# Two-layer graph attention with mean-gated merged expert MLP and residual output

A Trainium2 kernel in raw Bass, and a series of changes to it. Each change is traced through the code, then its result is given.

`edge_pass` walks `T` edge tiles of 128 destination-sorted edges (`T` = 79 at the checked size), cut by `group_sizes` into groups of `G` and the two groups of `LAST`. GpSimd gathers rows into the 18 slots of `ring`, multiplies half of `z` by `att` and adds `w2` into `w1` by accumulating DMA, one DMA per pair of tiles and one for the last tile alone. TensorE transposes and multiplies the root rows, ScalarE copies transposes, takes exponentials and scales rows by their shares in `weigh`, and VectorE forms logits, group softmax shares and the running sums in `acc`, which the sync engine stores. Each engine runs its own unrolled loop, its steps placed at build time by fixed distances or by tables such as `weigh_at`. Only semaphores such as `leaky`, `shares`, `weighted`, `w_added`, `summed` and `stored` order the engines, so a wait must never depend on work queued behind it.

## The inputs

The reference program's inputs, by name, type and shape:

~~~text
x: float32 [20000, 512]
src: int32 [10000]
dst: int32 [10000]
L0_gnn_Wl0: float32 [512, 512]
L0_gnn_bl0: float32 [512]
L0_gnn_Wr0: float32 [512, 512]
L0_gnn_br0: float32 [512]
L0_gnn_att0: float32 [4, 128]
L0_gnn_bias0: float32 [512]
L0_gnn_Wl1: float32 [512, 512]
L0_gnn_bl1: float32 [512]
L0_gnn_Wr1: float32 [512, 512]
L0_gnn_br1: float32 [512]
L0_gnn_att1: float32 [4, 128]
L0_gnn_bias1: float32 [512]
L0_ffn_gfc1_w: float32 [512, 512]
L0_ffn_gfc1_b: float32 [512]
L0_ffn_gfc2_w: float32 [8, 512]
L0_ffn_gfc2_b: float32 [8]
L0_ffn_W1: float32 [32, 512]
L0_ffn_b1: float32 [32]
L0_ffn_W2: float32 [512, 32]
L0_ffn_b2: float32 [512]
L0_ffn_ln_g: float32 [512]
L0_ffn_ln_b: float32 [512]
L0_ffn_tv_W1: float32 [8, 32, 512]
L0_ffn_tv_b1: float32 [8, 32]
L0_ffn_tv_W2: float32 [8, 512, 32]
L0_ffn_tv_b2: float32 [8, 512]
L0_ffn_tv_ln_g: float32 [8, 512]
L0_ffn_tv_ln_b: float32 [8, 512]
~~~

## The kernel

This version passes the check below. Parts that the changes do not touch are left out, as marked.

~~~python
import numpy as np
from contextlib import ExitStack
import concourse.bass as bass
from concourse import mybir
F32 = mybir.dt.float32
F32R = mybir.dt.float32r
BF16 = mybir.dt.bfloat16
I32 = mybir.dt.int32
U32 = mybir.dt.uint32
ALU = mybir.AluOpType
ACT = mybir.ActivationFunctionType
AX = mybir.AxisListType
P = 128
D = 512
H = 4
C = D // H
KC = D // P
F = 32
FS = 3 * F + 2
NE = 8
SLOPE = 0.2
EPS = 1e-5
MERGE = 0.03
BIG = 1e30
SKIP = 32768.0
G = 9
LAST = (4, 3)
CATCH = 30
LEAD = 7
R = 18
OWN, SRC = 0, 1
XR = 8
TR = 4
DR = 5
MR = 8
AR = 6
WR = 6
ZR = 3
GT = 4
GX = 9
OR = 6
FY = 8
VR = 12
def pipeline(n, steps):
    for k in range(-max(a for _, a in steps), n):
        for step, ahead in steps:
            if 0 <= k + ahead < n:
                step(k + ahead)
def need(eng, sem, value):
    if value > 0:
        eng.wait_ge(sem, value)
def chunks(ap):
    return ap.rearrange("p (c n) -> p c n", c=KC)
# ... lines 54 to 64 left out
        def _(pool):
            for q in semaphores:
                pool.sem_clear(q)
def group(nc, c, name, products, **rings):
    s = {p: c.enter_context(nc.semaphore(f"{name}_{p}")) for p in products.split()}
    for p, n in rings.items():
        s[p] = [c.enter_context(nc.semaphore(f"{name}_{p}{u}")) for u in range(n)]
    c.callback(lambda: clear(nc, [q for v in s.values() for q in (v if type(v) is list else [v])]))
    return s
def build(nc, x, xT, xT_rest, src, dst, w, out):
    N, E = x.shape[0], src.shape[0]
# ... lines 76 to 79 left out
    T = e_tiles
    W = T + len(group_sizes(T))
    ctx = ExitStack()
    def sb(name, shape, dt=F32):
        return ctx.enter_context(nc.sbuf_tensor(name, shape, dt))
    rows = [nc.dram_tensor(f"rows{l}", [N, 2, D], F32, kind="Internal") for l in range(2)]
    touched = [nc.dram_tensor(f"touched{l}", [P * T, D], F32, kind="Internal") for l in range(2)]
    ordered = nc.dram_tensor("ordered", [P * T + T, 2], I32, kind="Internal")
    trails = [nc.dram_tensor(f"trails{l}", [P, 2 * H], F32, kind="Internal") for l in range(2)]
    nT_table = nc.dram_tensor("nT_table", [-(-n_tiles // GT), P, KC, GT * P], F32, kind="Internal")
    with ctx:
# ... lines 91 to 99 left out
        g["gathered"] = [ctx.enter_context(nc.semaphore(f"gathered{u}")) for u in range(R)]
        g["gathered_before"] = [0] * R
        g["w_added"] = [ctx.enter_context(nc.semaphore(f"w_added{u}")) for u in range(WR // 2)]
        for k in ("pads_stored", "dst_all_loaded", "scattered", "window_loaded", "row_fetched", "join_stored"):
            g[k] = ctx.enter_context(nc.semaphore(k))
        g["banks"] = [ctx.enter_context(nc.psum_tensor(f"bank{i}", [P, D], F32)) for i in range(8)]
        with ExitStack() as gnn:
            def sb(name, shape, dt=F32):
                return gnn.enter_context(nc.sbuf_tensor(name, shape, dt))
# ... lines 109 to 123 left out
        with ExitStack() as c:
            def sb(name, shape, dt=F32):
                return c.enter_context(nc.sbuf_tensor(name, shape, dt))
# ... lines 127 to 135 left out
def transform_first(nc, g):
# ... lines 137 to 142 left out
    A = n_tiles
# ... lines 144 to 146 left out
    HIST, RANK = 2, 48
    hist_tiles = -(-e_tiles // HIST)
    OFFSETS = hist_tiles + 2
    DERIVE = RANK + e_tiles + 10
# ... lines 151 to 158 left out
    with ExitStack() as c:
        def sb(name, shape, dt=F32):
            return c.enter_context(nc.sbuf_tensor(name, shape, dt))
# ... lines 162 to 197 left out
        def _(sp):
            sp.dma_start(wl[:, :, :], weight_view(w["Wl0"])).then_inc(s["wl_loaded"], 16)
            def load(t):
                r, u = size(t), t % XR
                need(sp, s["normed"], t - XR + 1)
                sp.dma_start(xin[0:r, u, :], x[t * P:t * P + r, :]).then_inc(s["loaded"][u], 16)
            def load_T(t):
                r, u = size(t), t % TR
                need(sp, s["low"], t - TR + 1)
                if t < n_full:
                    sp.dma_start(xTin[:, u, :, :], xT[t, :, :, :]).then_inc(s["loaded_T"][u], 16)
                else:
                    sp.dma_start(xTin[:, u, :, 0:r], xT_rest[:, :, :]).then_inc(s["loaded_T"][u], 16)
            def store(t):
                r, u = size(t), t % DR
                sp.wait_ge(s["normed"], t + 1)
                sp.wait_ge(s["left"], t + 1)
                sp.dma_start(table[t * P:t * P + r, :, :], row[0:r, u, :, :]).then_inc(s["stored"][u], 16)
            pipeline(n_tiles, [(load, 9), (load_T, 8), (store, 0)])
            for u in range(DR):
                sp.wait_ge(s["stored"][u], 16 * len(range(u, n_tiles, DR)))
# ... lines 219 to 301 left out
        def _(dve):
            linked = 0
            def link(ins):
                nonlocal linked
                linked += 1
                ins.then_inc(s["chain"], 1)
                dve.wait_ge(s["chain"], linked)
# ... lines 309 to 356 left out
            def one_hots(t):
                if t < hist_tiles:
                    a, b = t * HIST, min(t * HIST + HIST, e_tiles)
                    dve.tensor_tensor(of_lo[:, a:b, :], count[:, 0:P].unsqueeze(1).to_broadcast([P, b - a, P]),
                                      lo_f[:, a:b].unsqueeze(2).to_broadcast([P, b - a, P]), ALU.is_equal)
# ... lines 362 to 379 left out
            def rank(t):
                i = t - RANK
                if not 0 <= i < e_tiles:
                    return
                j, side, step = edge_tile(i), i % 2, i // 2
                r = e_size(j)
                all_dst = dst_all[0:r, j:e_full * P:e_full] if j < e_full else dst_rest[0:r, :]
# ... lines 387 to 391 left out
                dve.scalar_tensor_tensor(junk[0:r, :], psV[side][0:r, :], 1.0, of_hi[0:r, j, :], ALU.mult, ALU.mult,
                                         accum_out=val[0:r, j:j + 1]).then_inc(s["valued"], 1)
                dve.tensor_tensor(offset[:, side, (step + 1) % 2, :], offset[:, side, step % 2, :], psJ[side], ALU.add).then_inc(s["running"], 1)
                dve.wait_ge(s["counted"], i + 1)
                dve.wait_ge(s["valued"], i + 1)
                dve.tensor_tensor(place[0:r, j:j + 1], val[0:r, j:j + 1], dup[0:r, j:j + 1], ALU.add).then_inc(s["placed"], 1)
            def derive(t):
# ... lines 399 to 402 left out
                W = T + len(group_sizes(T))
# ... lines 404 to 407 left out
                link(dve.tensor_copy(dest[:, :], window[:, :, 0]))
                link(dve.tensor_scalar(g["dst_row"][:, :], dest[:, 1:T + 1], float(N - 1), None, ALU.min))
                dve.tensor_copy(tail[:, :], dest[:, T:T + 1].to_broadcast([P, P])).then_inc(s["tail_spread"], 1)
                dve.tensor_tensor(unlike[:, :], dest[:, 1:T + 1], dest[:, 2:T + 2], ALU.not_equal)
# ... lines 412 to 414 left out
                dve.tensor_tensor_scan(inside[:, :], same[:, :], same[:, :], 1.0, ALU.mult, ALU.mult)
                a, at = 0, 0
                for n in group_sizes(T):
                    part = heads(same_w[:, a:a + H * (n + 1)])
                    dve.memset(part[:, :, 1:2], 1.0)
                    last = dve.tensor_copy(part[:, :, 2:], same[:, at + 1:at + n].unsqueeze(1).to_broadcast([P, H, n - 1]))
                    a, at = a + H * (n + 1), at + n
                link(last)
                link(dve.tensor_scalar(gap_w[:, 0:H * W], same_w[:, :], -1.0, BIG, ALU.add, ALU.mult))
# ... lines 424 to 433 left out
                link(dve.tensor_scalar(g["joins"][:, :], g["joins"][:, :], -1.0, BIG, ALU.add, ALU.mult))
            pipeline(n_tiles, [(measure, 5), (low, 3), (invert, 3), (left, 1), (one_hots, 1), (offsets, 1), (rank, 3), (derive, 0)])
        @block.tensor
        def _(pe):
# ... lines 438 to 448 left out
            def histogram(t):
                if t >= hist_tiles:
                    return
                pe.wait_ge(s["one_hots"], t + 1)
                for j in range(t * HIST, min(t * HIST + HIST, e_tiles)):
                    r = e_size(j)
                    last = pe.matmul(psH[j >= half], of_lo[0:r, j, :], of_hi[0:r, j, :], start=(j in (0, half)),
# ... lines 456 to 473 left out
            def look_up(t):
                i = t - RANK
                if 0 <= i < e_tiles:
                    j, side, step = edge_tile(i), i % 2, i // 2
                    r = e_size(j)
                    pe.wait_ge(s["digit_copied"], i + 1)
                    pe.wait_ge(s["running"], i + 1)
                    pe.matmul(psV[side][0:r, :], lo_T[:, side, 0:r], offset[:, side, step % 2, :], start=True, stop=True)
                    pe.matmul(psJ[side], of_lo[0:r, j, :], of_hi[0:r, j, :], start=True, stop=True).then_inc(s["looked_up"], 1)
            def tails_across(t):
                if t == DERIVE:
                    pe.wait_ge(s["tail_spread"], 1)
                    pe.transpose(psO[:, 0:P], tail[:, :], ident[:, :]).then_inc(s["tail_row"], 1)
            pipeline(n_tiles, [(digits_across, 6), (look_up, 4), (multiply, 2), (histogram, 0), (offset_sums, 0), (tails_across, 0)])
def edge_pass(nc, layer, g):
    T, w = g["T"], g["w"]
# ... lines 490 to 502 left out
    NC, W = len(sizes), T + len(sizes)
# ... lines 504 to 507 left out
    def columns(buf, i):
        a, b = span(i)
        return heads(buf[:, a:b])
# ... lines 511 to 513 left out
    def back(buf, a, b):
        return buf[:, a:b][:, ::-1]
    def share_of(buf, side, t, h):
        i = group_of[t]
        q = span(i)[0] + h * (sizes[i] + 1) + 1 + t - first[i]
        return buf[:, side, q:q + 1]
    def is_last(t):
        return t == T - 1 or group_of[t + 1] != group_of[t]
    weigh_at = []
    for t in range(T):
        i = group_of[t]
        ready = first[i] + sizes[i] + 1
        weigh_at.append(max(ready, weigh_at[-1] + (0 if t % 2 and t > T - CATCH else 1)) if t else ready)
    added_at = [weigh_at[min(t | 1, T - 1)] + 1 for t in range(T)]
    sum_at = [added_at[t] + 1 + t % 2 for t in range(T)]
    steps = sum_at[-1] + 1
    def due(k, at):
        return [t for t in range(T) if at[t] == k]
    with ExitStack() as c:
        def sb(name, shape, dt=F32):
            return c.enter_context(nc.sbuf_tensor(f"{name}_e{layer}", shape, dt))
        ring = sb("ring", [P, R, 3, D])
        nT = sb("nT", [P, 2, KC, P])
        z = sb("z", [P, ZR, 2, D])
        w1, w2 = sb("w1", [P, WR, D]), sb("w2", [P, WR, D])
        acc = sb("acc", [P, AR, D])
        root_bias = sb("root_bias", [33, D], F32R)
        lg = sb("lg", [P, 2, H * W])
        top, total = sb("top", [P, H * W]), sb("total", [P, H * W])
        peak, inv = (sb(k, [P, H * (top_size + 1)]) for k in ("peak", "inv"))
# ... lines 544 to 550 left out
        share, weigh_s = heads(z[:, 1, 0, :]), heads(z[:, 1, 1, :])
        share_T = heads(z[:, 2, 0, :])
        picked = nT[:, :, :, :].rearrange("p b c n -> p (b c n)")[:, 0:2 * H * T].rearrange("p (a h t) -> p a h t", a=2, h=H)
        s = group(nc, c, f"e{layer}", "w_loaded w_high w_low b_loaded chain ready transposed featT root z leaky product product_own logit "
                  "bottom exps shares weighted summed trail_set trail_stored others_loaded "
                  "share_exps share_sums share_in share_T share_copied shared joined cleared",
                  stored=AR)
        got, got0 = g["gathered"], list(g["gathered_before"])
        w_added, w0 = g["w_added"], [layer * 16 * len(range(2 * u, T, WR)) for u in range(WR // 2)]
        for t in range(T):
            g["gathered_before"][t % R] += 32
        block = c.enter_context(nc.Block(no_gpsimd_drain=True))
        late = [t for t in range(T) if sum_at[t] >= T]
        @block.sync
        def _(sp):
            for q in (0, 32):
                sp.dma_start(brow[q:q + 1, 0, :], as_row(w[f"br{layer}"])).then_inc(s["b_loaded"], 16)
                sp.dma_start(brow[q:q + 1, 1, :], as_row(w[f"bias{layer}"])).then_inc(s["b_loaded"], 16)
            sp.dma_start(raw, weight_view(w[following])).then_inc(s["w_loaded"], 16)
            def store(t):
                u = t % AR
                sp.wait_ge(s["summed"], t + 1)
                sp.dma_start(places[:, t, :], acc[:, u, :]).then_inc(s["stored"][u], 16)
            for t in range(T):
                if t == late[0]:
                    sp.wait_ge(s["trail_set"], 2)
                    sp.dma_start(trails[:, :], trail[:, :, :].rearrange("p a h -> p (a h)")).then_inc(s["trail_stored"], 16)
                if t == late[1]:
                    sp.wait_ge(s["trail_stored"], 16)
                    sp.dma_start(others.rearrange("p q a h -> p (q a h)"),
                                 bcast(trails[:, :].rearrange("q a -> (q a)"))).then_inc(s["others_loaded"], 16)
                store(t)
            sp.wait_ge(s["others_loaded"], 16)
            for u in range(AR):
                sp.wait_ge(s["stored"][u], 16 * len(range(u, T, AR)))
        @block.gpsimd
        def _(pool):
# ... lines 588 to 594 left out
            def add_own(t):
                if t % 2 == 0 and t < T - 1:
                    return
                b, n = t // 2 * 2 % WR, t % 2 + 1
                pool.wait_ge(s["weighted"], t + 1)
                pool.dma_start(w1[:, b:b + n, :], w2[:, b:b + n, :], accum_op=ALU.add).then_inc(w_added[b // 2], 16)
            def product_own(t):
                b = t % ZR
                pool.wait_ge(s["leaky"], t + 1)
                pool.tensor_tensor(z[:, b, 0, :], z[:, b, 0, :], att[:, :], ALU.mult).then_inc(s["product_own"], 1)
            for k in range(-LEAD, steps):
                if 0 <= k + 1 < T:
                    product_own(k + 1)
                for t in due(k, added_at):
                    add_own(t)
                if 0 <= k + LEAD < T:
                    gather(k + LEAD)
            pool.wait_ge(s["cleared"], 1)
            for u in range(AR):
                pool.wait_ge(s["stored"][u], 16 * len(range(u, T, AR)))
            pool.indirect_dma_start(first_row, None, touched[:, :],
                                    bass.IndirectOffsetOnAxis(g["join_row"][:, 0:1].bitcast(U32), 0),
                                    bounds_check=P * T - 1, oob_is_err=False).then_inc(g["row_fetched"], 16)
            pool.wait_ge(s["joined"], 1)
            pool.indirect_dma_start(touched[:, :], bass.IndirectOffsetOnAxis(g["join_row"][:, 0:1].bitcast(U32), 0),
                                    joined, None, bounds_check=P * T - 1, oob_is_err=False).then_inc(g["join_stored"], 16)
            pool.wait_ge(g["join_stored"], 16 * (layer + 1))
        @block.scalar
        def _(act):
            act.wait_ge(s["w_loaded"], 16)
            act.copy(whi[:, :, :], raw).then_inc(s["w_high"], 1)
            def copy_transposed(t):
                act.wait_ge(s["transposed"], t + 1)
                need(act, s["root"], t - 1)
                act.copy(nT[:, t % 2, :, :], chunks(psT[t % 2][:, :])).then_inc(s["featT"], 1)
# ... lines 630 to 636 left out
            def weigh(t):
                i, u, b = group_of[t], t % R, t % WR
                act.wait_ge(s["shares"], i + 1)
                need(act, s["summed"], t - WR + 1)
                for h in range(H):
                    act.activation(w1[:, b, h * C:(h + 1) * C], ring[:, u, 2, h * C:(h + 1) * C], ACT.Copy, scale=share_of(lg, SRC, t, h))
                for h in range(H):
                    last = act.activation(w2[:, b, h * C:(h + 1) * C], ring[:, u, 1, h * C:(h + 1) * C], ACT.Copy, scale=share_of(lg, OWN, t, h))
                last.then_inc(s["weighted"], 1)
            for k in range(-4, steps):
                if 0 <= k + 4 < T:
                    copy_transposed(k + 4)
                for t in due(k, weigh_at):
                    weigh(t)
                if 0 <= k < T:
                    exps(k)
            act.wait_ge(s["share_in"], 1)
            act.activation(share, share, ACT.Exp).then_inc(s["share_exps"], 1)
            act.activation(gain[:, :], gain[:, :], ACT.Exp).then_inc(s["share_exps"], 1)
            act.wait_ge(s["share_T"], 1)
            act.copy(share_T, heads(psW[:, :])).then_inc(s["share_copied"], 1)
        @block.vector
        def _(dve):
            linked = 0
            def link(ins):
                nonlocal linked
                linked += 1
                ins.then_inc(s["chain"], 1)
                dve.wait_ge(s["chain"], linked)
# ... lines 666 to 676 left out
            dve.tensor_tensor(wlo[:, :, :], raw, whi[:, :, :].bitcast(F32), ALU.subtract).then_inc(s["w_low"], 1)
            def pair_sums(t):
                u, b = t % R, t % ZR
                dve.wait_ge(got[u], got0[u] + 32 * (t // R + 1))
                dve.wait_ge(s["root"], t + 1)
                need(dve, s["logit"], t - ZR + 1)
                dve.tensor_tensor(z[:, b, :, :], psR[t % 2][:, :].unsqueeze(1).to_broadcast([P, 2, D]), ring[:, u, 1:3, :],
                                  ALU.add).then_inc(s["z"], 1)
            def leaky(t):
                b = t % ZR
                dve.wait_ge(s["z"], t + 1)
                dve.scalar_tensor_tensor(z[:, b, :, :], z[:, b, :, :], SLOPE, z[:, b, :, :], ALU.mult, ALU.max).then_inc(s["leaky"], 1)
            def product(t):
                b = t % ZR
                dve.wait_ge(s["leaky"], t + 1)
                dve.tensor_tensor(z[:, b, 1, :], z[:, b, 1, :], att[:, :], ALU.mult).then_inc(s["product"], 1)
            def logits(t):
                b, i = t % ZR, group_of[t]
                dve.wait_ge(s["product"], t + 1)
                dve.wait_ge(s["product_own"], t + 1)
                dve.tensor_reduce(columns2(lg, i)[:, :, :, t - first[i] + 1], z[:, b, :, :].rearrange("p a (h c) -> p a h c", h=H), AX.X,
                                  ALU.add).then_inc(s["logit"], 1)
            def peaks(t):
                if not is_last(t):
                    return
                i = group_of[t]
                at, n = first[i], sizes[i]
                a, b = span(i)
                l, m = columns2(lg, i), peak[:, 0:b - a]
                dve.wait_ge(s["logit"], t + 1)
                if i:
                    dve.tensor_scalar(l[:, SRC, :, 0], columns(top, i - 1)[:, :, sizes[i - 1]], gap[:, at:at + 1], None, ALU.add)
                link(dve.tensor_tensor(l[:, OWN, :, 1:], l[:, OWN, :, 1:], start_gap[:, at:at + n].unsqueeze(1).to_broadcast([P, H, n]),
                                       ALU.add))
                link(dve.tensor_tensor(m, lg[:, OWN, a:b], lg[:, SRC, a:b], ALU.max))
                link(dve.tensor_tensor_scan(m, gap_w[:, a:b], m, -BIG, ALU.add, ALU.max))
                link(dve.tensor_tensor_scan(back(top, a, b), back(gap_w, a + 1, b + 1), m[:, ::-1], -BIG, ALU.add, ALU.max))
                dve.tensor_tensor(lg[:, :, a:b], lg[:, :, a:b], top[:, a:b].unsqueeze(1).to_broadcast([P, 2, b - a]),
                                  ALU.subtract).then_inc(s["bottom"], 1)
            def sums_up(t):
                if not is_last(t):
                    return
# ... lines 719 to 729 left out
                dve.tensor_tensor(lg[:, :, a:b], lg[:, :, a:b], v.unsqueeze(1).to_broadcast([P, 2, b - a]),
                                  ALU.mult).then_inc(s["shares"], 1)
            def accumulate(t):
                b = t % WR
                dve.wait_ge(w_added[b // 2], w0[b // 2] + 16 * (t // WR + 1))
                need(dve, s["stored"][t % AR], 16 * (t // AR))
                if t == 0:
                    dve.tensor_copy(acc[:, 0, :], w1[:, b, :]).then_inc(s["summed"], 1)
                elif group_of[t] == group_of[t - 1]:
                    dve.wait_ge(s["summed"], t)
                    dve.scalar_tensor_tensor(acc[:, t % AR, :], acc[:, (t - 1) % AR, :], same[:, t:t + 1], w1[:, b, :],
                                             ALU.mult, ALU.add).then_inc(s["summed"], 1)
                else:
                    carried = columns2(lg, group_of[t])[:, SRC, :, 0]
                    dve.wait_ge(s["summed"], t)
                    for h in range(H):
                        last = dve.scalar_tensor_tensor(acc[:, t % AR, h * C:(h + 1) * C], acc[:, (t - 1) % AR, h * C:(h + 1) * C],
                                                        carried[:, h:h + 1], w1[:, b, h * C:(h + 1) * C], ALU.mult, ALU.add)
                    last.then_inc(s["summed"], 1)
            for k in range(-3, T):
                for step, ahead in ((leaky, 2), (logits, 1), (pair_sums, 3), (product, 2), (peaks, 1)):
                    if 0 <= k + ahead < T:
                        step(k + ahead)
                for t in due(k, sum_at):
                    accumulate(t)
                if k >= 0:
                    sums_up(k)
                if k == T - 1:
                    dve.wait_ge(s["shares"], NC)
                    dve.tensor_copy(trail[:, 0, :], columns(top, NC - 1)[:, :, sizes[-1]]).then_inc(s["trail_set"], 1)
                    dve.tensor_copy(trail[:, 1, :], columns(total, NC - 1)[:, :, sizes[-1]]).then_inc(s["trail_set"], 1)
            for i, n in enumerate(sizes):
                dve.tensor_copy(picked[:, 0, :, first[i]:first[i] + n], columns(top, i)[:, :, 1:])
                last = dve.tensor_copy(picked[:, 1, :, first[i]:first[i] + n], columns(total, i)[:, :, 1:])
            link(last)
            link(dve.tensor_tensor(picked.rearrange("p a h t -> p (a h) t"), picked.rearrange("p a h t -> p (a h) t"),
                                   first_end[:, :].unsqueeze(1).to_broadcast([P, 2 * H, T]), ALU.mult))
            link(dve.tensor_reduce(picked2[:, :, :], picked, AX.X, ALU.add))
            mine = picked2
            for t in late[:-3]:
                accumulate(t)
            dve.wait_ge(s["others_loaded"], 16)
            link(dve.tensor_tensor(share, others[:, :, 0, :].rearrange("p q h -> p h q"),
                                   g["joins"][:, :].unsqueeze(1).to_broadcast([P, H, P]), ALU.add))
            link(dve.tensor_reduce(best[:, :], share, AX.X, ALU.max))
            link(dve.tensor_tensor(best[:, :], best[:, :], mine[:, 0, :], ALU.max))
            link(dve.tensor_tensor(gain[:, :], mine[:, 0, :], best[:, :], ALU.subtract))
            dve.tensor_tensor(share, share, best[:, :].unsqueeze(2).to_broadcast([P, H, P]), ALU.subtract).then_inc(s["share_in"], 1)
            dve.wait_ge(s["share_exps"], 2)
            link(dve.tensor_tensor(weigh_s, share, others[:, :, 1, :].rearrange("p q h -> p h q"), ALU.mult))
            dve.sem_inc(s["share_sums"], 1)
            link(dve.tensor_reduce(sums[:, :], weigh_s, AX.X, ALU.add))
            link(dve.tensor_tensor(gain[:, :], gain[:, :], mine[:, 1, :], ALU.mult))
            link(dve.tensor_tensor(sums[:, :], sums[:, :], gain[:, :], ALU.add))
            link(dve.tensor_scalar(sums[:, :], sums[:, :], g["no_join"][:, 0:1], None, ALU.add))
            link(dve.reciprocal(scale4[:, :], sums[:, :]))
            link(dve.tensor_tensor(gain[:, :], gain[:, :], scale4[:, :], ALU.mult))
            for t in late[-3:]:
                accumulate(t)
            dve.wait_ge(s["summed"], T)
            dve.memset(first_row, 0.0).then_inc(s["cleared"], 1)
            dve.wait_ge(g["row_fetched"], 16 * (layer + 1))
            for h in range(H):
                last = dve.tensor_scalar(first_row[:, h * C:(h + 1) * C], first_row[:, h * C:(h + 1) * C], gain[:, h:h + 1], None,
                                         ALU.mult)
            link(last)
            dve.wait_ge(s["shared"], 1)
            for h in range(H):
                last = dve.scalar_tensor_tensor(joined[:, h * C:(h + 1) * C], psA[:, h * C:(h + 1) * C], scale4[:, h:h + 1],
                                                first_row[:, h * C:(h + 1) * C], ALU.mult, ALU.add)
            last.then_inc(s["joined"], 1)
        @block.tensor
        def _(pe):
            def transposes(t):
                u = t % R
                pe.wait_ge(got[u], got0[u] + 32 * (t // R + 1))
                need(pe, s["featT"], t - 1)
                for cc in range(KC):
                    last = pe.transpose(psT[t % 2][:, cc * P:(cc + 1) * P], ring[:, u, 0, cc * P:(cc + 1) * P], ident[:, :])
                last.then_inc(s["transposed"], 1)
            def roots(t):
                b = t % 2
                pe.wait_ge(s["featT"], t + 1)
                need(pe, s["z"], t - 1)
                for cc in range(KC):
                    pe.matmul(psR[b][:, :], nT[:, b, cc, :], wr[:, cc, :], start=(cc == 0), stop=False)
                if t == 0:
                    pe.wait_ge(s["ready"], 1)
                pe.matmul(psR[b][:, :], bias_ones[:, :], root_bias[:, :], start=False, stop=True).then_inc(s["root"], 1)
            pipeline(T, [(transposes, 5), (roots, 4)])
            pe.wait_ge(s["share_sums"], 1)
            for h in range(H):
                last = pe.transpose(psW[:, h * P:(h + 1) * P], weigh_s[:, h, :], ident[:, :])
            last.then_inc(s["share_T"], 1)
            pe.wait_ge(s["share_copied"], 1)
            pe.wait_ge(s["summed"], T)
            for h in range(H):
                last = pe.matmul(psA[:, h * C:(h + 1) * C], share_T[:, h, :], acc[:, (T - 1) % AR, h * C:(h + 1) * C],
                                 start=True, stop=True)
            last.then_inc(s["shared"], 1)
def group_sizes(T):
    sizes = []
    while sum(sizes) < T - sum(LAST):
        sizes.append(min(G, T - sum(LAST) - sum(sizes)))
    return sizes + list(LAST)
def fetch_over(pool, g, layer, to, t, r, sem):
    pool.indirect_dma_start(to, None, g["touched"][layer][:, :],
                            bass.IndirectOffsetOnAxis(g["node_slot"][0:r, t:t + 1].bitcast(U32), 0),
                            bounds_check=P * g["T"] - 1, oob_is_err=False).then_inc(sem, 16)
def transform_second(nc, g):
# ... lines 840 to 846 left out
    with ExitStack() as c:
        def sb(name, shape, dt=F32):
            return c.enter_context(nc.sbuf_tensor(name, shape, dt))
# ... lines 850 to 861 left out
        def _(sp):
            def load(t):
                r, u = size(t), t % VR
                need(sp, s["features"], t - VR + 1)
                sp.dma_start(vin[0:r, u, :], before[t * P:t * P + r, 1, :]).then_inc(s["loaded"][u], 16)
            def store(t):
                r, u = size(t), t % VR
                sp.wait_ge(s["left"], t + 1)
                sp.dma_start(table[t * P:t * P + r, :, :], row[0:r, u, :, :]).then_inc(s["stored"][u], 16)
            pipeline(n_tiles, [(load, 11), (store, 0)])
            for u in range(VR):
                sp.wait_ge(s["stored"][u], 16 * len(range(u, n_tiles, VR)))
        @block.gpsimd
        def _(pool):
            def fetch(t):
                r, u = size(t), t % VR
                pool.wait_ge(s["loaded"][u], 16 * (t // VR + 1))
                fetch_over(pool, g, 0, vin[0:r, u, :], t, r, replaced[u])
            pipeline(n_tiles, [(fetch, 0)])
        @block.scalar
        def _(act):
            act.dma_start(g["shift"][1][:, :], bcast(w["bl1"])).then_inc(s["vectors_loaded"], 16)
            act.dma_start(add_bias[:, :], bcast(w["bias1"])).then_inc(s["vectors_loaded"], 16)
            act.dma_start(g["wr"][:, :, :], weight_view(w["Wr1"])).then_inc(s["wr_loaded"], 16)
            def exps(t):
                r, b = size(t), t % 4
                act.wait_ge(s["negative"], t + 1)
                act.activation(mn[0:r, b, :], mn[0:r, b, :], ACT.Exp).then_inc(s["exps"], 1)
            def high(t):
                r, b = size(t), t % 3
                act.wait_ge(s["transposed"], t + 1)
                need(act, s["multiplied"], t - 2)
                act.copy(hi[:, b, :, 0:r], chunks(psT[b][:, :])[:, :, 0:r]).then_inc(s["high"], 1)
            pipeline(n_tiles, [(high, 4), (exps, 7)])
            act.wait_ge(s["wr_loaded"], 16)
        @block.vector
        def _(dve):
# ... lines 899 to 902 left out
            def negative(t):
                r, u, b = size(t), t % VR, t % 4
                dve.wait_ge(replaced[u], replaced0[u] + 16 * (t // VR + 1))
                need(dve, s["features"], t - 3)
                dve.tensor_scalar(mn[0:r, b, :], vin[0:r, u, :], 0.0, None, ALU.min).then_inc(s["negative"], 1)
            def features(t):
                r, u, b = size(t), t % VR, t % 4
# ... lines 910 to 919 left out
            def left(t):
                r, u = size(t), t % VR
                dve.wait_ge(s["multiplied"], t + 1)
                dve.tensor_tensor(row[0:r, u, 1, :], psL[t % 3][0:r, :], shift[0:r, :], ALU.add).then_inc(s["left"], 1)
            pipeline(n_tiles, [(low, 3), (features, 6), (left, 1), (negative, 8)])
        @block.tensor
        def _(pe):
            def transposes(t):
                r, b = size(t), t % 3
                pe.wait_ge(s["features"], t + 1)
                need(pe, s["low"], t - 2)
                for cc in range(KC):
                    last = pe.transpose(psT[b][:, cc * P:cc * P + r], row[0:r, t % VR, 0, cc * P:(cc + 1) * P], ident[0:r, 0:r])
                last.then_inc(s["transposed"], 1)
            def multiply(t):
                r, ps = size(t), psL[t % 3]
                pe.wait_ge(s["low"], t + 1)
                need(pe, s["left"], t - 2)
                multiply_split(pe, ps[0:r, :], hi[:, t % 3, :, 0:r], lo[:, t % 2, :, 0:r], whi, wlo).then_inc(s["multiplied"], 1)
            pipeline(n_tiles, [(transposes, 5), (multiply, 2)])
def multiply_split(pe, ps, hi, lo, whi, wlo):
    for cc in range(KC):
# ... lines 942 to 945 left out
def gate(nc, g, inputs):
# ... lines 947 to 954 left out
    def width(q):
        return min(N - q * GT * P, GT * P)
    with ExitStack() as c:
        def sb(name, shape, dt=F32):
            return c.enter_context(nc.sbuf_tensor(name, shape, dt))
# ... lines 960 to 978 left out
        def _(sp):
            def load(t):
                r, u = size(t), t % GX
                need(sp, s["x1"], t - GX + 1)
                sp.dma_start(vin[0:r, u, :], before[t * P:t * P + r, 1, :]).then_inc(s["loaded"][u], 16)
                sp.dma_start(xin[0:r, u, :], x[t * P:t * P + r, :]).then_inc(s["loaded"][u], 16)
            def store(t):
                r, u = size(t), t % OR
                sp.wait_ge(s["shifted"], t + 1)
                sp.dma_start(out[t * P:t * P + r, :], shifted[0:r, u, :]).then_inc(s["stored"][u], 16)
            def store_T(t):
                q, last = divmod(t, GT)
                if last == GT - 1 or t == n_tiles - 1:
                    n = width(q)
                    sp.wait_ge(s["high"], t + 1)
                    sp.dma_start(nT_table[q, :, :, 0:n], nT[:, q % 2, :, 0:n]).then_inc(s["stored_T"][q % 2], 16)
            pipeline(n_tiles, [(load, 14), (store, 5), (store_T, 3)])
            inputs["load"](sp)
            for u in range(OR):
                sp.wait_ge(s["stored"][u], 16 * len(range(u, n_tiles, OR)))
            for u in range(2):
                sp.wait_ge(s["stored_T"][u], 16 * len(range(u, groups, 2)))
        @block.gpsimd
        def _(pool):
            def fetch(t):
                r, u = size(t), t % GX
                pool.wait_ge(s["loaded"][u], 32 * (t // GX + 1))
                fetch_over(pool, g, 1, vin[0:r, u, :], t, r, replaced[u])
            pipeline(n_tiles, [(fetch, 0)])
        @block.scalar
        def _(act):
# ... lines 1010 to 1025 left out
            def high(t):
                r, b, q = size(t), t % 3, t // GT
                act.wait_ge(s["transposed"], t + 1)
                need(act, s["multiplied"], KC * (q - 2))
                at = (t % GT) * P
                act.copy(hi[:, q % 3, :, at:at + r], chunks(psT[b][:, :])[:, :, 0:r])
                need(act, s["stored_T"][q % 2], 16 * (q // 2))
                act.copy(nT[:, q % 2, :, at:at + r], chunks(psT[b][:, :])[:, :, 0:r]).then_inc(s["high"], 1)
            def relu(t):
                q, cc = divmod(t, GT)
# ... lines 1036 to 1046 left out
        def _(dve):
# ... lines 1048 to 1069 left out
            def low(t):
# ... lines 1071 to 1073 left out
                dve.tensor_tensor(lo[:, q % 3, :, at:at + r], chunks(psT[b][:, :])[:, :, 0:r],
                                  hi[:, q % 3, :, at:at + r].bitcast(F32), ALU.subtract).then_inc(s["low"], 1)
            dve.memset(norm_weights[:, :], MERGE).then_inc(s["weights_set"], 1)
            dve.wait_ge(s["weights_set"], 1)
# ... lines 1078 to 1088 left out
        def _(pe):
# ... lines 1090 to 1096 left out
            def multiply(t):
                q, cc = divmod(t, GT)
                m, n, b, cols = q * KC + cc, width(q), q % 3, slice(cc * P, (cc + 1) * P)
                pe.wait_ge(s["low"], min(q * GT + GT, n_tiles))
                need(pe, s["units"], m - KC + 1)
                for k in range(KC):
# ... lines 1103 to 1114 left out
def merge_inputs(nc, c, w, g):
    w1m, b1m = g["w1m"], g["b1m"]
    def sb(name, shape):
        return c.enter_context(nc.sbuf_tensor(name, shape, F32))
# ... lines 1119 to 1125 left out
    loaded = c.enter_context(nc.semaphore("merge_loaded"))
# ... lines 1127 to 1144 left out
def merge(nc, g, inputs):
# ... lines 1146 to 1149 left out
    with ExitStack() as c:
        def sb(name, shape):
            return c.enter_context(nc.sbuf_tensor(name, shape, F32))
        high = c.enter_context(nc.sbuf_tensor("w2_high", [FS, D], F32R))
# ... lines 1154 to 1156 left out
        spread_s = c.enter_context(nc.semaphore("mean_spread"))
        gated = c.enter_context(nc.semaphore("gate_product"))
        chain = c.enter_context(nc.semaphore("merge_chain"))
# ... lines 1160 to 1162 left out
        def _(sp):
            sp.wait_ge(loaded, all_loaded)
        @block.tensor
        def _(pe):
            pe.wait_ge(spread_s, 1)
            pe.wait_ge(loaded, all_loaded)
            for cc in range(KC):
                last = pe.matmul(banks[1][:, 0:NE], spread[:, cc, :], gfc2T[:, cc, :],
                                 start=(cc == 0), stop=(cc == KC - 1))
            last.then_inc(gated, 1)
        @block.vector
        def _(dve):
            n = 0
            def link(ins):
                nonlocal n
                n += 1
                ins.then_inc(chain, 1)
                dve.wait_ge(chain, n)
            dve.memset(g["hidden"][3 * F:FS, :, :].bitcast(F32), 1.0)
            link(dve.memset(is_low[:, :], 0.0))
            link(dve.memset(is_low[2 * F:FS, :], -1.0))
            link(dve.memset(is_low[3 * F:3 * F + 1, :], 0.0))
            dve.tensor_copy(spread[:, :, :], mean[:, :].unsqueeze(2).to_broadcast([P, KC, P])).then_inc(spread_s, 1)
            dve.wait_ge(gated, 1)
            link(dve.tensor_tensor(gv[:, :], banks[1][:, 0:NE], gfc2b[:, :], ALU.add))
            dve.wait_ge(loaded, all_loaded)
            for e in range(NE):
                for to, tv, r in ((w1m[:, :, 0, :], tv1[:, :, e, :], P), (w2m[:, :], tv2[:, e, :], FS),
                                  (b1m[:, :], tvb1[:, e:e + 1], 3 * F)):
                    link(dve.scalar_tensor_tensor(to, tv, gv[0:r, e:e + 1], to, ALU.mult, ALU.add))
            for q in (1, 2):
                dve.tensor_copy(w1m[:, :, q, :], w1m[:, :, 0, :])
            link(dve.tensor_copy(high[:, :], w2m[:, :]))
            link(dve.scalar_tensor_tensor(w2parts[:, :], high[:, :].bitcast(F32), is_low[:, :], w2m[:, :],
                                          ALU.mult, ALU.add))
def ffn(nc, out, g):
# ... lines 1199 to 1206 left out
    def width(q):
        return min(N - q * GT * P, GT * P)
    def group_at(t, step):
        if t % GT == 0:
            step(t // GT)
    with ExitStack() as c:
        def sb(name, shape):
            return c.enter_context(nc.sbuf_tensor("f_" + name, shape, F32))
# ... lines 1215 to 1223 left out
        def _(sp):
            def load_T(t):
                def step(q):
                    n, u = width(q), q % 5
                    need(sp, s["second"], (q - 4) * GT)
                    sp.dma_start(nT[:, u, :, 0:n], nT_table[q, :, :, 0:n]).then_inc(s["loaded_T"][u], 16)
                group_at(t, step)
            pipeline(n_tiles, [(load_T, 17)])
        @block.gpsimd
        def _(pool):
            def add(t):
                r, u = size(t), t % FY
                pool.wait_ge(s["scaled"], t + 1)
                pool.dma_start(out[t * P:t * P + r, :], y[0:r, u, :], accum_op=ALU.add).then_inc(added[u], 16)
            pipeline(n_tiles, [(add, 0)])
            for u in range(FY):
                pool.wait_ge(added[u], added0[u] + 16 * len(range(u, n_tiles, FY)))
        @block.vector
        def _(dve):
            def low_units(t):
                def step(q):
                    n, b, low = width(q), q % 2, slice(F, 2 * F)
                    dve.wait_ge(s["units"], q + 1)
# ... lines 1247 to 1270 left out
        def _(act):
            def units(t):
                def step(q):
                    n, b = width(q), q % 2
                    act.wait_ge(s["first"], q + 1)
                    need(act, s["second"], (q - 1) * GT)
                    act.activation(hidden[0:3 * F, b, 0:n], psH[b][0:3 * F, 0:n], ACT.Relu, bias=b1m[:, 0:1]).then_inc(s["units"], 1)
                group_at(t, step)
            def root(t):
                r, m = size(t), mv[0:size(t), t % MR, :]
                act.wait_ge(s["aggregated"], t + 1)
                act.activation(m[:, 1:2], m[:, 1:2], ACT.Sqrt, bias=eps[0:r, :]).then_inc(s["scale"], 1)
            def centre(t):
                r, u, m = size(t), t % FY, mv[0:size(t), t % MR, :]
                act.wait_ge(s["offset"], t + 1)
                if t >= FY:
                    act.wait_ge(added[u], added0[u] + 16 * (t // FY))
                act.activation(y[0:r, u, :], psO[t % FO][0:r, :], ACT.Identity, scale=m[:, 1:2], bias=m[:, 0:1]).then_inc(s["centred"], 1)
            pipeline(n_tiles, [(centre, 3), (root, 5), (units, 11)])
        @block.tensor
        def _(pe):
            def first(t):
                def step(q):
                    n, b, u = width(q), q % 2, q % 5
                    pe.wait_ge(s["loaded_T"][u], 16 * (q // 5 + 1))
                    need(pe, s["hidden"], q - 1)
                    for cc in range(KC):
                        last = pe.matmul(psH[b][0:3 * F, 0:n], w1m[:, cc, :, :].rearrange("p a f -> p (a f)"), nT[:, u, cc, 0:n],
                                         start=(cc == 0), stop=(cc == KC - 1))
                    last.then_inc(s["first"], 1)
                group_at(t, step)
            def second(t):
                r, q, at, ps = size(t), t // GT, (t % GT) * P, psO[t % FO]
                pe.wait_ge(s["hidden"], q + 1)
                need(pe, s["centred"], t - FO + 1)
                pe.matmul(ps[0:r, :], hidden[:, q % 2, at:at + r], w2parts[:, :], start=True, stop=False)
                for cc in range(KC):
                    last = pe.matmul(ps[0:r, cc * P:(cc + 1) * P], nT[:, q % 5, cc, at:at + r], ident[:, :], start=False, stop=(cc == KC - 1))
                last.then_inc(s["second"], 1)
            pipeline(n_tiles, [(second, 7), (first, 12)])
def kernel(**a):
# ... lines 1312 to 1336 left out
    for name, v in flat.items():
        v = np.ascontiguousarray(v)
        arrays[f"in_{name}"] = v
        w[name] = nc.dram_tensor(f"in_{name}", v.shape, mybir.dt.from_np(v.dtype), kind="ExternalInput").ap()
    shape = np.asarray(a["x"]).shape
    out = nc.dram_tensor("out", shape, F32, kind="ExternalOutput").ap()
# ... lines 1343 to 1346 left out
~~~

## The check

Each version is built for the chip and then run in the instruction-level simulator with its race detector on. The run must end, and the outputs must be finite and agree with the reference within bounds. A version can fail by a data race (a PSUM bank conflict among them), a semaphore race, a deadlock, NaN or inf, wrong values, a read of memory that it has not written, or a refusal by the build. The simulator fills memory that was never written with NaN and refuses most reads of bytes that still belong to an earlier tile.

## Change 1, to the kernel above

~~~diff
--- before.py
+++ after.py
@@ -23,10 +23,10 @@
 MERGE = 0.03
 BIG = 1e30
 SKIP = 32768.0
-G = 9
-LAST = (4, 3)
+G = 10
+LAST = (5, 4)
 CATCH = 30
-LEAD = 7
+LEAD = 6
 R = 18
 OWN, SRC = 0, 1
 XR = 8
@@ -524,11 +524,9 @@
         i = group_of[t]
         ready = first[i] + sizes[i] + 1
         weigh_at.append(max(ready, weigh_at[-1] + (0 if t % 2 and t > T - CATCH else 1)) if t else ready)
-    added_at = [weigh_at[min(t | 1, T - 1)] + 1 for t in range(T)]
-    sum_at = [added_at[t] + 1 + t % 2 for t in range(T)]
-    steps = sum_at[-1] + 1
-    def due(k, at):
-        return [t for t in range(T) if at[t] == k]
+    steps = weigh_at[-1] + 5
+    def due(k, at, late):
+        return [t for t in range(T) if at[t] + late == k]
     with ExitStack() as c:
         def sb(name, shape, dt=F32):
             return c.enter_context(nc.sbuf_tensor(f"{name}_e{layer}", shape, dt))
@@ -560,7 +558,7 @@
         for t in range(T):
             g["gathered_before"][t % R] += 32
         block = c.enter_context(nc.Block(no_gpsimd_drain=True))
-        late = [t for t in range(T) if sum_at[t] >= T]
+        late = [t for t in range(T) if weigh_at[t] + 3 > T]
         @block.sync
         def _(sp):
             for q in (0, 32):
@@ -605,7 +603,7 @@
             for k in range(-LEAD, steps):
                 if 0 <= k + 1 < T:
                     product_own(k + 1)
-                for t in due(k, added_at):
+                for t in due(k, weigh_at, 1):
                     add_own(t)
                 if 0 <= k + LEAD < T:
                     gather(k + LEAD)
@@ -646,7 +644,7 @@
             for k in range(-4, steps):
                 if 0 <= k + 4 < T:
                     copy_transposed(k + 4)
-                for t in due(k, weigh_at):
+                for t in due(k, weigh_at, 0):
                     weigh(t)
                 if 0 <= k < T:
                     exps(k)
@@ -747,17 +745,15 @@
                                                         carried[:, h:h + 1], w1[:, b, h * C:(h + 1) * C], ALU.mult, ALU.add)
                     last.then_inc(s["summed"], 1)
             for k in range(-3, T):
-                for step, ahead in ((leaky, 2), (logits, 1), (pair_sums, 3), (product, 2), (peaks, 1)):
+                for step, ahead in ((leaky, 2), (logits, 1), (pair_sums, 3), (product, 2), (peaks, 1), (sums_up, 0)):
                     if 0 <= k + ahead < T:
                         step(k + ahead)
-                for t in due(k, sum_at):
-                    accumulate(t)
-                if k >= 0:
-                    sums_up(k)
                 if k == T - 1:
                     dve.wait_ge(s["shares"], NC)
                     dve.tensor_copy(trail[:, 0, :], columns(top, NC - 1)[:, :, sizes[-1]]).then_inc(s["trail_set"], 1)
                     dve.tensor_copy(trail[:, 1, :], columns(total, NC - 1)[:, :, sizes[-1]]).then_inc(s["trail_set"], 1)
+                for t in due(k, weigh_at, 3):
+                    accumulate(t)
             for i, n in enumerate(sizes):
                 dve.tensor_copy(picked[:, 0, :, first[i]:first[i] + n], columns(top, i)[:, :, 1:])
                 last = dve.tensor_copy(picked[:, 1, :, first[i]:first[i] + n], columns(total, i)[:, :, 1:])
@@ -766,8 +762,9 @@
                                    first_end[:, :].unsqueeze(1).to_broadcast([P, 2 * H, T]), ALU.mult))
             link(dve.tensor_reduce(picked2[:, :, :], picked, AX.X, ALU.add))
             mine = picked2
-            for t in late[:-3]:
-                accumulate(t)
+            for k in range(T, steps - 2):
+                for t in due(k, weigh_at, 3):
+                    accumulate(t)
             dve.wait_ge(s["others_loaded"], 16)
             link(dve.tensor_tensor(share, others[:, :, 0, :].rearrange("p q h -> p h q"),
                                    g["joins"][:, :].unsqueeze(1).to_broadcast([P, H, P]), ALU.add))
@@ -784,8 +781,9 @@
             link(dve.tensor_scalar(sums[:, :], sums[:, :], g["no_join"][:, 0:1], None, ALU.add))
             link(dve.reciprocal(scale4[:, :], sums[:, :]))
             link(dve.tensor_tensor(gain[:, :], gain[:, :], scale4[:, :], ALU.mult))
-            for t in late[-3:]:
-                accumulate(t)
+            for k in range(steps - 2, steps):
+                for t in due(k, weigh_at, 3):
+                    accumulate(t)
             dve.wait_ge(s["summed"], T)
             dve.memset(first_row, 0.0).then_inc(s["cleared"], 1)
             dve.wait_ge(g["row_fetched"], 16 * (layer + 1))
@@ -816,7 +814,7 @@
                 if t == 0:
                     pe.wait_ge(s["ready"], 1)
                 pe.matmul(psR[b][:, :], bias_ones[:, :], root_bias[:, :], start=False, stop=True).then_inc(s["root"], 1)
-            pipeline(T, [(transposes, 5), (roots, 4)])
+            pipeline(T, [(transposes, 6), (roots, 4)])
             pe.wait_ge(s["share_sums"], 1)
             for h in range(H):
                 last = pe.transpose(psW[:, h * P:(h + 1) * P], weigh_s[:, h, :], ident[:, :])
~~~

The change raises `G` and `LAST`, lowers `LEAD`, accumulates each tile three steps after `weigh_at`, moves `sums_up` and the trail copies ahead of `accumulate`, redefines `late`, and issues `transposes` earlier. Two things are to be checked: whether every `summed` count that `weigh` awaits is reachable without an `exps` queued behind that `weigh`, and whether `late[0]` is summed before the vector engine waits for `others_loaded`.

`weigh_at` lets an odd tile share its predecessor's step once `t > T - CATCH`, here above 49. The group 60–69 is ready at step 71, so tiles 60 and 61 are weighed at 71, 62 and 63 at 72, 64 and 65 at 73, 66 and 67 at 74. `need(act, s["summed"], t - WR + 1)` makes `weigh(66)` wait for `accumulate(60)`, due at 71 + 3 = 74.

Tile 74 ends the first `LAST` group, 70–74. In step 74 `(sums_up, 0)` now precedes `accumulate` on the vector engine. Its shares are exponentials, which the Trainium skill's page "ScalarE: Activation LUTs" leaves to ScalarE alone: `exps(74)`, issued after that step's `weigh` calls. So `weigh(66)` waits for `accumulate(60)`, which stands behind `sums_up(74)`, which waits for `exps(74)`, which stands behind `weigh(66)`.

At the second place `late[0]` is tile 72, due at step 80 and inside `range(T, steps - 2)`, 79 to 84, so it precedes the wait. Step 74 comes earlier, and there both engines stop for good.

Verdict: it deadlocks.

Result: the version deadlocked.

~~~text
DeadlockException: Deadlock detected!
simulate(): machine quiescent with 27 timeline(s) still parked — deadlock:
  core 0 I-10844: parked on SemWait { wait: SyncWait { sync_type: semaphore, id: 202, ant_name: Some("e0_summed"), wait_mode: sem_ge_imm, wait_value: Some(61), wait_reg: None }, receive_overhead_ns: 8 }
  core 0 I-10845: parked on DeviceAcquire { device: Engine { engine: Activation, component: WAIT_STAGE }, role: OTHER, parts: DeviceParts { mask: 65535, mode: 0 } }
  core 0 I-10846: parked on DeviceAcquire { device: Engine { engine: Activation, component: WAIT_STAGE }, role: OTHER, parts: DeviceParts { mask: 65535, mode: 0 } }
  core 0 I-10847: parked on DeviceAcquire { device: Engine { engine: Activation, component: WAIT_STAGE }, role: OTHER, parts: DeviceParts { mask: 65535, mode: 0 } }
[cut]
~~~

## Change 2, to the kernel above

This one passes the check and is taken as given; some later changes start from it.

~~~diff
--- before.py
+++ after.py
@@ -23,10 +23,10 @@
 MERGE = 0.03
 BIG = 1e30
 SKIP = 32768.0
-G = 9
-LAST = (4, 3)
+G = 10
+LAST = (5, 4)
 CATCH = 30
-LEAD = 7
+LEAD = 6
 R = 18
 OWN, SRC = 0, 1
 XR = 8
@@ -524,11 +524,9 @@
         i = group_of[t]
         ready = first[i] + sizes[i] + 1
         weigh_at.append(max(ready, weigh_at[-1] + (0 if t % 2 and t > T - CATCH else 1)) if t else ready)
-    added_at = [weigh_at[min(t | 1, T - 1)] + 1 for t in range(T)]
-    sum_at = [added_at[t] + 1 + t % 2 for t in range(T)]
-    steps = sum_at[-1] + 1
-    def due(k, at):
-        return [t for t in range(T) if at[t] == k]
+    steps = weigh_at[-1] + 5
+    def due(k, at, late):
+        return [t for t in range(T) if at[t] + late == k]
     with ExitStack() as c:
         def sb(name, shape, dt=F32):
             return c.enter_context(nc.sbuf_tensor(f"{name}_e{layer}", shape, dt))
@@ -560,7 +558,7 @@
         for t in range(T):
             g["gathered_before"][t % R] += 32
         block = c.enter_context(nc.Block(no_gpsimd_drain=True))
-        late = [t for t in range(T) if sum_at[t] >= T]
+        late = [t for t in range(T) if weigh_at[t] + 3 >= T]
         @block.sync
         def _(sp):
             for q in (0, 32):
@@ -605,7 +603,7 @@
             for k in range(-LEAD, steps):
                 if 0 <= k + 1 < T:
                     product_own(k + 1)
-                for t in due(k, added_at):
+                for t in due(k, weigh_at, 1):
                     add_own(t)
                 if 0 <= k + LEAD < T:
                     gather(k + LEAD)
@@ -646,7 +644,7 @@
             for k in range(-4, steps):
                 if 0 <= k + 4 < T:
                     copy_transposed(k + 4)
-                for t in due(k, weigh_at):
+                for t in due(k, weigh_at, 0):
                     weigh(t)
                 if 0 <= k < T:
                     exps(k)
@@ -750,7 +748,7 @@
                 for step, ahead in ((leaky, 2), (logits, 1), (pair_sums, 3), (product, 2), (peaks, 1)):
                     if 0 <= k + ahead < T:
                         step(k + ahead)
-                for t in due(k, sum_at):
+                for t in due(k, weigh_at, 3):
                     accumulate(t)
                 if k >= 0:
                     sums_up(k)
@@ -766,8 +764,9 @@
                                    first_end[:, :].unsqueeze(1).to_broadcast([P, 2 * H, T]), ALU.mult))
             link(dve.tensor_reduce(picked2[:, :, :], picked, AX.X, ALU.add))
             mine = picked2
-            for t in late[:-3]:
-                accumulate(t)
+            for k in range(T, steps - 2):
+                for t in due(k, weigh_at, 3):
+                    accumulate(t)
             dve.wait_ge(s["others_loaded"], 16)
             link(dve.tensor_tensor(share, others[:, :, 0, :].rearrange("p q h -> p h q"),
                                    g["joins"][:, :].unsqueeze(1).to_broadcast([P, H, P]), ALU.add))
@@ -784,8 +783,9 @@
             link(dve.tensor_scalar(sums[:, :], sums[:, :], g["no_join"][:, 0:1], None, ALU.add))
             link(dve.reciprocal(scale4[:, :], sums[:, :]))
             link(dve.tensor_tensor(gain[:, :], gain[:, :], scale4[:, :], ALU.mult))
-            for t in late[-3:]:
-                accumulate(t)
+            for k in range(steps - 2, steps):
+                for t in due(k, weigh_at, 3):
+                    accumulate(t)
             dve.wait_ge(s["summed"], T)
             dve.memset(first_row, 0.0).then_inc(s["cleared"], 1)
             dve.wait_ge(g["row_fetched"], 16 * (layer + 1))
@@ -816,7 +816,7 @@
                 if t == 0:
                     pe.wait_ge(s["ready"], 1)
                 pe.matmul(psR[b][:, :], bias_ones[:, :], root_bias[:, :], start=False, stop=True).then_inc(s["root"], 1)
-            pipeline(T, [(transposes, 5), (roots, 4)])
+            pipeline(T, [(transposes, 6), (roots, 4)])
             pe.wait_ge(s["share_sums"], 1)
             for h in range(H):
                 last = pe.transpose(psW[:, h * P:(h + 1) * P], weigh_s[:, h, :], ident[:, :])
~~~

## Change 3, on top of change 2

~~~diff
--- before.py
+++ after.py
@@ -816,7 +816,7 @@
                 if t == 0:
                     pe.wait_ge(s["ready"], 1)
                 pe.matmul(psR[b][:, :], bias_ones[:, :], root_bias[:, :], start=False, stop=True).then_inc(s["root"], 1)
-            pipeline(T, [(transposes, 6), (roots, 4)])
+            pipeline(T, [(transposes, 5), (roots, 4)])
             pe.wait_ge(s["share_sums"], 1)
             for h in range(H):
                 last = pe.transpose(psW[:, h * P:(h + 1) * P], weigh_s[:, h, :], ident[:, :])
~~~

The change issues `transposes` five tiles ahead instead of six in the tensor engine's pipeline, leaving `roots` at four. Two things are to be checked: whether `transposes`, `copy_transposed` and `roots` can always proceed through `transposed`, `featT` and `root` without a cycle of waits, and whether each `psT` bank is rewritten only after `copy_transposed` has read its earlier tile.

The tensor queue now reads transposes 0, transposes 1, roots 0, transposes 2, roots 1, and so on: `transposes(t)` sits between `roots(t - 2)` and `roots(t - 1)`. `copy_transposed(t)` waits for `transposed` at `t + 1`, from an earlier entry, and for `root` at `t - 1`, which `roots(t - 2)` supplies, also ahead of `transposes(t)`. `roots(t)` waits for `featT` at `t + 1`, given by `copy_transposed(t)`, and for `z` at `t - 1`, given by `pair_sums(t - 2)`, which needs `root` only up to `roots(t - 2)`, besides its gather and `logit` at `t - 4`. The entries ahead of these on the scalar and vector queues, such as `exps(t - 5)` and `sums_up(t - 6)`, need no `root` past `roots(t - 2)` either. Every wait points to earlier entries, so no circle closes.

`psT[t % 2]` last held tile `t - 2`. `need(pe, s["featT"], t - 1)` passes only when tiles 0 to `t - 2` have been copied, and the count rides on `act.copy` itself. In the other direction `transposed` rides on the last of four transposes; the Trainium skill's page "TensorE: Matmul & The Clock Gate" has matmuls complete in program order, so it covers all four. Each bank is read before it is rewritten.

Verdict: it passes the check.

Result: the version passed the check.

## Change 4, on top of change 3

~~~diff
--- before.py
+++ after.py
@@ -23,10 +23,10 @@
 MERGE = 0.03
 BIG = 1e30
 SKIP = 32768.0
-G = 10
-LAST = (5, 4)
+G = 9
+LAST = (4, 3)
 CATCH = 30
-LEAD = 6
+LEAD = 7
 R = 18
 OWN, SRC = 0, 1
 XR = 8
~~~

The change sets `G` to 9, `LAST` to (4, 3) and `LEAD` to 7, with the steps still taken from `weigh_at`. Two things are to be checked: whether a `gather` seven tiles ahead refills a `ring` slot only after `weigh` has read it, and whether an `accumulate` whose pair spans two groups needs only `shares` from a `sums_up` already issued.

`gather(t)` is issued in pool step `t - 7`. Its slot held tile `t - 18`. A group of nine is ready ten steps after its first tile, so `weigh_at` never exceeds `t + 10`, and tile `t - 18` is weighed by step `t - 8`. The ring keeps its one step of margin.

With `T` = 79 the last two groups of nine are 54–62 and 63–71. Odd tiles above 49 share a step, so tiles 54 and 55 are weighed at 64, and tile 62 at 68; `accumulate(62)` is due at 71. Tile 62 is even, so its `w_added` comes from `add_own(63)`, issued in pool step `weigh_at[63] + 1` = 74.

That entry stands behind `product_own(74)` of pool step 73, which waits for `leaky(74)` of vector step 72. Also, `weigh(63)` needs `shares` from `sums_up(71)`, which follows the accumulations within step 71. Vector step 71 stops in `accumulate(62)` ahead of both. The vector engine waits for the pool's DMA, the pool waits for the vector engine, and neither moves.

Verdict: it deadlocks.

Result: the version deadlocked.

~~~text
DeadlockException: Deadlock detected!
simulate(): machine quiescent with 25 timeline(s) still parked — deadlock:
  Core 0: DVE waits for PL, PL waits for DVE.
  Core 0: DVE is stuck at I-12243 (EventSemaphore, just before kernel.py:738): w_added1 (Sem119) is 160 and must be >= 176. PL I-9899 (DMACopy, kernel.py:598) would add 16, but comes 2 instructions after I-9895, where PL is stuck; 15 more instructions would add to it.
  Core 0: PL is stuck at I-9895 (TensorTensor, kernel.py:602): e0_leaky (Sem194) is 74 and must be >= 75. DVE I-12258 (TensorScalarPtr, kernel.py:686) would add 1, but comes 8 instructions after I-12243, where DVE is stuck; 4 more instructions would add to it.
  Core 0: PE is stuck at I-13511 (Matmult, k
~~~

## Change 5, on top of change 2

~~~diff
--- before.py
+++ after.py
@@ -558,7 +558,7 @@
         for t in range(T):
             g["gathered_before"][t % R] += 32
         block = c.enter_context(nc.Block(no_gpsimd_drain=True))
-        late = [t for t in range(T) if weigh_at[t] + 3 >= T]
+        late = [t for t in range(T) if weigh_at[t] + 3 > T]
         @block.sync
         def _(sp):
             for q in (0, 32):
~~~

The change makes `late` begin with the first tile whose `weigh_at[t] + 3` exceeds `T`, instead of equalling or exceeding it. Two things are to be checked: whether the stores before `late[0]` can finish without the exchange through `trails`, and whether `late[0]` is summed before the vector engine waits for `others_loaded`, so that the sync engine reaches the load at `late[1]`.

With `T` = 79, `weigh_at` is 76 for tiles 70 and 71, 77 for 72 and 73, 78 for 74, 80 for 75, 81 for 76 and 77, 82 for 78. The strict test makes `late[0]` 72 and `late[1]` 73, so `store(70)` and `store(71)` now precede the `trail_set` wait. Their sums are due at 76 + 3 = 79, the first step of `range(T, steps - 2)`. Those calls need `w_added` of their own pair and the stores of tiles 64 and 65, already queued ahead on the sync engine. Neither reads `others`, so the two stores finish unaided.

`steps` is 82 + 5 = 87, so that range runs 79 to 84. `accumulate(72)` is due at 80 and `accumulate(77)` at 84, all before `dve.wait_ge(s["others_loaded"], 16)`. Tiles 76 and 77 reuse the `acc` slots of 70 and 71, whose stores come before `late[0]`. `trail_set` reached 2 in step 78. The sync engine thus stores the trail, passes `store(72)`, and issues the load at tile 73. Only tile 78, due at 85, follows the wait.

Verdict: it passes the check.

Result: the version passed the check.
